# A change to a kernel

A Trainium2 kernel in raw Bass. Each change is traced through the code before it is run; then its result is given, and at the end why.

## The inputs

The reference program's inputs, by name, type and shape:

~~~text
x: float32 [3125, 256]
src: int32 [50000]
dst: int32 [50000]
L0_gnn_W1: float32 [256, 512]
L0_gnn_b1: float32 [512]
L0_gnn_W2: float32 [512, 512]
L0_gnn_b2: float32 [512]
L0_gnn_W3: float32 [512, 512]
L0_gnn_b3: float32 [512]
L0_gnn_Wfc: float32 [512, 256]
L0_gnn_bfc: float32 [256]
L0_ffn_gate_w: float32 [256, 8]
L0_ffn_gate_b: float32 [8]
L0_ffn_w1: float32 [8, 256, 1024]
L0_ffn_b1: float32 [8, 1024]
L0_ffn_w2: float32 [8, 1024, 256]
L0_ffn_b2: float32 [8, 256]
~~~

## The kernel

This version passes the check below. Parts that the changes do not touch are left out, as marked.

~~~python
from contextlib import ExitStack
import numpy as np
import concourse.bass as bass
from concourse import mybir
F32 = mybir.dt.float32
F32R = mybir.dt.float32r
F16 = mybir.dt.float16
I32 = mybir.dt.int32
U32 = mybir.dt.uint32
ALU = mybir.AluOpType
ACT = mybir.ActivationFunctionType
AX = mybir.AxisListType
RMAX = bass.bass_isa.ReduceOp.max
P = 128
N = 3125
D = 256
H = 512
NT = -(-N // P)
# ... lines 19 to 25 stand in the diff
KEYW = 1024
# ... lines 27 to 40 stand in the diff
CUTS = (0, 2, 8, NT)
NPIECE = len(CUTS) - 1
LT = 2
NG = -(-NT // LT)
GN = LT * P
NE = 8
F = 1024
FM = F // P
C = -(-5 * N // (4 * NE))
CE = C + C % 2
SLOTS = NE * C
ROW = D + 2
ST = -(-C // P)
FMAX = float(np.finfo(np.float32).max)
def build(nc, io):
# ... lines 56 to 58 left out
    with ExitStack() as ctx:
        def sb(name, shape, dt):
            return ctx.enter_context(nc.sbuf_tensor(name, shape, dt))
        def sem(name):
            return ctx.enter_context(nc.semaphore(name))
        t = {}
        at_at = -(-nc.sbuf_base // 32) * 32
        t["AT"] = sb("AT", [P, NT, NP], F16)
        work_at = -(-nc.sbuf_base // 32) * 32
        t["work"] = sb("work", [P, 13312], F32)
# ... lines 69 to 71 left out
        t["agg_parts"] = [[over_work(f"agg_{name}_{slot}", word + n * 4 * P, [4, P])
                           for n, name in enumerate(("hi", "lo"))] for slot, word in enumerate((12288, 4608, 8704))]
        t["ident"] = sb("ident", [P, P], F32)
        t["ident16"] = sb("ident16", [P, P], F16)
        for name, shape, dt in (
            ("stats", [P, NT, 6], F32), ("mean_var", [P, NT, 2], F32), ("rstd", [P, NT], F32),
# ... lines 78 to 93 left out
        t["x2_dram"] = nc.dram_tensor("x2_dram", (N, D), F32).ap()
        t["slots_out"] = nc.dram_tensor("slots_out", (SLOTS, D), F32).ap()
# ... lines 96 to 98 left out
        free_words, at = t["AT"][:, :, :].rearrange("p t n -> p (t n)").bitcast(F32), 0
        t["free"] = {}
        for name, words, pattern, sizes in (
            ("x2", NT * D, "p (t d) -> p t d", dict(t=NT)),
            ("wfc", 4 * D, "p (k n) -> p k n", dict(k=4)), ("bfc", D, None, {}),
            ("gate_w", 2 * NE, "p (k e) -> p k e", dict(k=2)), ("gate_b", NE, None, {}),
            ("xnt", 2 * 2 * P, "p (r k m) -> p r k m", dict(r=2, k=2)), ("junk", D, None, {}),
            ("w1_in", 2 * 2 * F, "p (r k f) -> p r k f", dict(r=2, k=2)), ("w2_in", FM * D, "p (k d) -> p k d", dict(k=FM)),
            ("w1_hi_0", 2 * F, "r", [2, F]), ("w1_lo_0", 2 * F, "r", [2, F]), ("w1_hi_1", 2 * F, "r", [2, F]),
            ("w1_lo_1", 2 * F, "r", [2, F]), ("w2_hi", FM * D, "r", [FM, D]), ("w2_lo", FM * D, "r", [FM, D]),
            ("hid_full", 3 * CE, "p (r c) -> p r c", dict(r=3)), ("y_st", ST * D, "p (s d) -> p s d", dict(s=ST)),
            ("b2", NE * D, "p (e d) -> p e d", dict(e=NE)),
# ... lines 111 to 122 left out
        assert at <= NT * NP // 2
        w2_at = at_at + 4 * w2_word
        t["wfc_parts"] = [nc.alloc_sbuf_tensor_at(f"wfc_{name}", [P, 4, D], F32R, offset=w2_at + n * 16 * D)
                          for n, name in enumerate(("hi", "lo"))]
        t["h3t_parts"] = [[nc.alloc_sbuf_tensor_at(f"h3t_{name}_{slot}", [P, 4, P], F32R,
                                                   offset=w2_at + 32 * D + (2 * slot + n) * 16 * P)
                           for n, name in enumerate(("hi", "lo"))] for slot in range(2)]
        assert 8 * D + 16 * P <= 2 * FM * D
        for name in ("tri", "ones"):
            t["free"][name] = t["free"][name].bitcast(F16)
        t["free"]["b1_rows"] = t["free"]["b1_rows"][0:NE * FM, :]
        adjacency(nc, io, t, E, EFULL, EREST)
        convolutions(nc, io, t)
        experts(nc, io, t)
def adjacency(nc, io, t, E, EFULL, EREST):
    with ExitStack() as ctx:
        def sb(name, shape, dt):
            return ctx.enter_context(nc.sbuf_tensor(name, shape, dt))
        def sem(name):
            return ctx.enter_context(nc.semaphore(name))
# ... lines 143 to 152 stand in the diff
        key_f, low_f, win_f = (prep_f[:, n * ET:(n + 1) * ET] for n in range(5, 8))
        o = 8 * ET
        win_ids = prep_f[:, o:o + NW]
        tile_no = prep_f[:, o + NW:o + NW + 8]
        wmin = prep_f[:, o + NW + 8:o + NW + 12]
        wmax = prep_f[:, o + NW + 12:o + NW + 16]
        o += NW + 16
        from_lo = prep_f[:, o:o + NW * ETB].rearrange("p (w b) -> p w b", b=ETB)
        to_hi = prep_f[:, o + NW * ETB:o + 2 * NW * ETB].rearrange("p (w b) -> p w b", b=ETB)
        o += 2 * NW * ETB
        reach = prep_f[:, o:o + 2 * NW * ETB].rearrange("p (w b) -> p w b", b=ETB)
        reach_1 = prep_f[:, o + 2 * NW * ETB:o + 2 * NW * ETB + 2 * NW]
# ... lines 165 to 173 stand in the diff
        root = sb("root", [P, NT], F32)
# ... lines 175 to 182 stand in the diff
        x_blank = sem("x_blank")
        x_in = sem("x_in")
        pool_step = sem("pool_step")
        consts_set = sem("consts_set")
        dve_step = sem("dve_step")
        fields_set = sem("fields_set")
        turned = sem("turned")
        keys_set = sem("keys_set")
        reach_set = sem("reach_set")
        reach_max = sem("reach_max")
        ranges_set = sem("ranges_set")
        oh_ready = sem("oh_ready")
        oh_free = sem("oh_free")
        win_ready = sem("win_ready")
# ... lines 197 to 203 stand in the diff
        @block.sync
        def _(sp):
            sp.wait_ge(edges_blank, 2)
            for name, ints in (("dst", dst_i), ("src", src_i)):
                full = EFULL // P * P
                sp.dma_start(ints[:, 0:full].rearrange("p (b e) -> p b e", e=P),
                             io[name][0:full * P].rearrange("(b p e) -> p b e", p=P, e=P)).then_inc(edges_in, 16)
                sp.dma_start(ints[0:EFULL - full, full:full + P],
                             io[name][full * P:EFULL * P].rearrange("(p e) -> p e", e=P)).then_inc(edges_in, 16)
                sp.dma_start(ints[EFULL - full:EFULL - full + 1, full:full + EREST],
                             io[name][EFULL * P:E].rearrange("(p e) -> p e", p=1)).then_inc(edges_in, 16)
            sp.wait_ge(x_blank, 1)
            sp.dma_start(x_all[:, 0:NT - 1, :],
                         io["x"][0:(NT - 1) * P, :].rearrange("(t p) d -> p t d", p=P)).then_inc(x_in, 16)
            sp.dma_start(x_all[0:LAST, NT - 1, :], io["x"][(NT - 1) * P:N, :]).then_inc(x_in, 16)
        @block.gpsimd
        def _(pool):
            pool.memset(dst_i[:, 3 * P:4 * P], NOWHERE).then_inc(edges_blank, 1)
            pool.memset(src_i[:, 3 * P:4 * P], NOWHERE).then_inc(edges_blank, 1)
            pool.memset(x_all[:, NT - 1, :], 0.0).then_inc(x_blank, 1)
            pool.memset(ident[:, :], 0.0).then_inc(pool_step, 1)
            pool.wait_ge(pool_step, 1)
            pool.affine_select(out=ident[:, :], in_=ident[:, :], compare_op=ALU.not_equal, fill=1.0, base=0,
                               pattern=[[-1, P]], channel_multiplier=1).then_inc(pool_step, 1)
            pool.wait_ge(pool_step, 2)
            pool.tensor_copy(ident16[:, :], ident[:, :]).then_inc(consts_set, 1)
            pool.iota(win_ids, [[1, NW]], base=0, channel_multiplier=0,
                      allow_small_or_imprecise_dtypes=True).then_inc(consts_set, 1)
            pool.iota(tile_no[:, 0:4], [[P, ETB]], base=1, channel_multiplier=1,
                      allow_small_or_imprecise_dtypes=True).then_inc(consts_set, 1)
            pool.iota(tile_no[:, 4:8], [[-P, ETB]], base=ET, channel_multiplier=-1,
                      allow_small_or_imprecise_dtypes=True).then_inc(consts_set, 1)
            pool.iota(iota16, [[1, WCOL]], base=0, channel_multiplier=0,
# ... lines 237 to 255 stand in the diff
            def then(ins):
                done[0] += 1
# ... lines 258 to 277 stand in the diff
                                       ALU.is_ge, ALU.mult))
                dve.scalar_tensor_tensor(out=reach[:, 0:NW, b], in0=win_ids, scalar=wmax[:, b:b + 1],
                                         in1=to_hi[:, :, b], op0=ALU.is_le, op1=ALU.mult)
# ... lines 281 to 300 stand in the diff
            tile = dve.alloc_register("dve_edge_tile")
            range_regs = [dve.alloc_register(f"dve_range_{n}") for n in range(2 * WPT)]
            dve.reg_mov(slot, 0)
# ... lines 304 to 335 stand in the diff
                then(dve.tensor_tensor(newton[:, :], r[:, :], r[:, :], ALU.mult))
                then(dve.scalar_tensor_tensor(out=newton[:, :], in0=newton[:, :], scalar=-0.5, in1=value[:, :],
                                              op0=ALU.mult, op1=ALU.mult))
                then(dve.scalar_tensor_tensor(out=r[:, :], in0=newton[:, :], scalar=1.5, in1=r[:, :],
                                              op0=ALU.add, op1=ALU.mult))
        @block.scalar
        def _(act):
            act.sem_inc(turn_out, 1)
# ... lines 344 to 352 stand in the diff
                act.wait_ge(turn_ready, d * TURNS + i + 1)
                into = AT[:, d:d + 1, :] if isinstance(d, int) else AT[:, bass.ds(d, 1), :]
                act.activation(into[:, :, i * TBLK * P:(i * TBLK + k) * P].rearrange("p a n -> p (a n)"),
                               turn_ps[:, i % 2, 0:k * P], ACT.Copy).then_inc(turn_out, 1)
# ... lines 357 to 364 stand in the diff
                for half in range(2):
                    destinations(pair * 2 + (half + 1), 1 - half)
            for i in range(TURNS):
                turned_out(NT - 1, i)
            act.wait_ge(roots_set, 1)
            act.activation(root[:, :], deg[:, :], ACT.Sqrt).then_inc(roots_set, 1)
# ... lines 371 to 377 stand in the diff
                    pe.wait_ge(keys_set, n)
# ... lines 379 to 408 stand in the diff
                if i == 0:
                    pe.wait_ge(win_out, (d + 1) * WPT)
                pe.wait_ge(turn_out, d * TURNS + max(i - 1, 0) + 1)
                for k in range(min(TBLK, NT - i * TBLK)):
# ... lines 413 to 432 stand in the diff
            return ctx.enter_context(nc.semaphore(name))
        AT, work, ident, ident16 = t["AT"], t["work"], t["ident"], t["ident16"]
        mean_var, rstd, dinv, logits = t["mean_var"], t["rstd"], t["dinv"], t["logits"]
        scale, stats2, mean_var2, var2, root2, rstd2, newton2 = (
            t[name] for name in ("scale", "stats2", "mean_var2", "var2", "root2", "rstd2", "newton2"))
        h_dram, agg_dram = t["h_dram"], t["agg_dram"]
        h_in = work[:, 0:3200].rearrange("p (t f) -> p t f", t=NT)
        parts = [work[:, a:a + 3200].bitcast(F16).rearrange("p (c t f) -> p c t f", c=2, t=NT)
                 for a in (3200, 6400)]
        agg_st = work[:, 9600:9600 + N]
        w_hi, w_lo = t["w_parts"]
        agg_parts = t["agg_parts"]
        bias = work[:, 4096:4096 + H]
        w_in = work[:, 4608:4608 + 2 * H].rearrange("p (k n) -> p k n", k=2)
        agg_in = [work[:, a:a + 4 * GN].rearrange("p (k n) -> p k n", k=4) for a in range(5632, 5632 + 3 * 4 * GN, 4 * GN)]
        y_ring = work[:, 9728:9728 + 2 * H].rearrange("p (r n) -> p r n", r=2)
        h_ring = work[:, 9728 + 2 * H:9728 + 5 * H].rearrange("p (r n) -> p r n", r=3)
# ... lines 450 to 455 left out
        banks = ctx.enter_context(nc.psum_tensor("banks", [P, 8, 512], F32))
# ... lines 457 to 479 left out
        first = [sum(KF[:layer]) for layer in range(4)]
# ... lines 481 to 486 left out
        block = ctx.enter_context(nc.Block())
        @block.sync
        def _(sp):
            stored = 0
            for layer, k in enumerate(KF):
                for j in range(k):
                    n = first[layer] + j
# ... lines 494 to 506 left out
                    else:
                        for i, (a, b) in enumerate(zip(CUTS, CUTS[1:])):
                            if j == 0:
                                for place in range(3):
                                    sp.wait_ge(h_stored[place], 16 * len(range(place, (layer - 1) * NT + b, 3)))
# ... lines 512 to 514 left out
                def load_aggregates(g):
                    nonlocal chunks_in
                    a, b = g * GN, min(N, (g + 1) * GN)
                    while chunks_in < CH and CS[chunks_in] < b:
                        sp.wait_ge(agg_stored[chunks_in], 16 * first[layer + 1])
# ... lines 520 to 522 left out
                for j in range(k):
                    n = first[layer] + j
                    if n == first[layer] + k - 1:
# ... lines 526 to 528 left out
                        for half in range(k // 2):
                            halves = first[layer] // 2 + half
                            if half:
                                sp.wait_ge(w_lo_set, halves)
                            sp.dma_start(w_in, weights[layer][0].rearrange("(k p) n -> p k n", p=P)
                                         [:, 2 * half:2 * half + 2, :]).then_inc(w_landed, 16)
# ... lines 535 to 543 left out
                for g in range(NG + 3):
# ... lines 545 to 548 left out
                    if layer == 2 and g < NG:
                        tiles = range(g * LT, min(NT, (g + 1) * LT))
                        if tiles[-1] == NT - 1:
                            assert len(tiles) == 1
# ... lines 553 to 556 left out
                    if layer == 2 and g == 0:
                        sp.dma_start(wfc, io["L0_gnn_Wfc"].rearrange("(k p) n -> p k n", p=P)).then_inc(heads_landed, 16)
                        sp.dma_start(bfc, io["L0_gnn_bfc"].rearrange("(o n) -> o n", o=1)
                                     .to_broadcast([P, D])).then_inc(heads_landed, 16)
# ... lines 561 to 567 left out
                    if layer == 2 and g == 5:
                        sp.dma_start(z["b2"], io["L0_ffn_b2"].rearrange("(o e) d -> o (e d)", o=1)
                                     .to_broadcast([P, NE * D])).then_inc(t["b_landed"], 16)
# ... lines 571 to 591 left out
        def _(pool):
# ... lines 593 to 597 left out
            for layer, k in enumerate(KF):
# ... lines 599 to 602 left out
                for tile in range(NT if layer < 2 else NT + 3):
# ... lines 604 to 613 left out
                    if layer == 2 and tile >= 3:
# ... lines 615 to 617 left out
                        pool.tensor_tensor(x2[0:m, tile - 3, :], x2[0:m, tile - 3, :], bfc[0:m, :],
                                           ALU.add).then_inc(xb_set, 1)
# ... lines 620 to 623 left out
        def _(dve):
            done = [0]
            def then(ins):
                done[0] += 1
                ins.then_inc(conv_step, 1)
                dve.wait_ge(conv_step, done[0])
# ... lines 630 to 636 left out
            def residual(tile):
# ... lines 638 to 640 left out
                dve.tensor_tensor(x2[0:m, tile, :], banks[0:m, 4 + tile % 2, 0:D], x2[0:m, tile, :],
                                  ALU.add).then_inc(x2_set, 1)
                dve.wait_ge(x2_set, tile + 1)
                then(dve.bn_stats(stats2[0:m, tile, :], x2[0:m, tile, :]))
                then(dve.bn_aggr(mean_var2[0:m, tile, :], stats2[0:m, tile, :]))
                dve.tensor_scalar(var2[0:m, tile:tile + 1], mean_var2[0:m, tile, 1:2], 1e-5, None,
                                  ALU.add).then_inc(var_set, 1)
            def normed(tile):
# ... lines 649 to 654 left out
                then(dve.scalar_tensor_tensor(out=r, in0=a, scalar=1.5, in1=r, op0=ALU.add, op1=ALU.mult))
                dve.tensor_scalar(xn2[0:m, tile, 0:D], x2[0:m, tile, :], mean_var2[0:m, tile, 0:1], r,
# ... lines 657 to 659 left out
            for layer, k in enumerate(KF):
                for j in range(k):
                    n = first[layer] + j
                    for i, (a, b) in enumerate(zip(CUTS, CUTS[1:])):
                        dve.wait_ge(h_landed[i], landed(n, i))
                        if layer == 0:
                            for tile in range(a, b):
                                last = dve.tensor_scalar(h_in[:, tile, :], h_in[:, tile, :], mean_var[:, tile, 0:1],
                                                         rstd[:, tile:tile + 1], ALU.subtract, ALU.mult)
                            last.then_inc(norm_set, 1)
# ... lines 670 to 675 left out
                for half in range(k // 2):
                    halves = first[layer] // 2 + half + 1
                    dve.wait_ge(w_hi_set, halves)
                    dve.tensor_tensor(w_lo[:, 2 * half:2 * half + 2, :], w_in,
                                      w_hi[:, 2 * half:2 * half + 2, :].bitcast(F32), ALU.subtract).then_inc(w_lo_set, 1)
                aggregate_out(first[layer + 1] - 1, layer)
                dve.wait_ge(bias_landed, 16 * (layer + 1))
                for tile in range(NT + 4):
                    if tile < NT:
# ... lines 685 to 689 left out
                        if tile < 2:
                            for c in range(CH):
                                dve.wait_ge(agg_stored[c], 16 * first[layer + 1])
                        dve.scalar_tensor_tensor(out=y_ring[0:m, at % 2, :], in0=banks[0:m, tile % 2, :],
                                                 scalar=dinv[0:m, tile:tile + 1], in1=bias[0:m, :],
                                                 op0=ALU.mult, op1=ALU.add).then_inc(z_out, 1)
                    if layer < 2 and 1 <= tile <= NT:
# ... lines 697 to 699 left out
                        dve.tensor_reduce(peak[0:m, tile - 1:tile], h_ring[0:m, at % 3, :], AX.X,
# ... lines 701 to 716 left out
                if layer < 2:
                    dve.wait_ge(peak_set, (layer + 1) * NT)
                    dve.tensor_reduce(peak_1[:, :], peak[:, :], AX.X, ALU.max).then_inc(peak_row, 1)
                    dve.wait_ge(peak_found, layer + 1)
                    then(dve.tensor_scalar(expo[:, 0:1], peak_all[:, :].bitcast(I32), 23, None,
                                           ALU.logical_shift_right))
                    then(dve.tensor_scalar(expo[:, 1:2], expo[:, 0:1], -1.0, 268.0, ALU.mult, ALU.add))
                    then(dve.tensor_scalar(expo[:, 1:2], expo[:, 1:2], 253.0, None, ALU.min))
                    then(dve.tensor_scalar(expo[:, 2:3], expo[:, 1:2], -1.0, 254.0, ALU.mult, ALU.add))
                    dve.tensor_scalar(scale[:, layer + 1, :].bitcast(I32), expo[:, 1:3], 23, None,
                                      ALU.logical_shift_left).then_inc(scale_set, 1)
            dve.wait_ge(zeros_set, 2)
            for a, b, m in ((0, NT - 1, P), (NT - 1, NT, LAST)):
                dve.wait_ge(logit_ready, NT)
                dve.tensor_tensor(logits[0:m, a:b, :],
                                  banks[0:m, 7, a * NE:b * NE].rearrange("p (t e) -> p t e", e=NE),
                                  gate_b[0:m, :].rearrange("p (o e) -> p o e", o=1).to_broadcast([m, b - a, NE]),
                                  ALU.add).then_inc(conv_step, 1)
        @block.scalar
        def _(act):
# ... lines 737 to 745 left out
            def agg_high(layer, tile):
# ... lines 747 to 750 left out
                if tile < 3 and agg_parts[at % 3] is agg_parts[0]:
                    for c in range(CH):
                        act.wait_ge(agg_stored[c], 16 * first[layer + 1])
# ... lines 754 to 758 left out
            def turned_out(tile):
                m = rows(tile)
                act.wait_ge(h3_turned, tile + 1)
                if tile >= 2:
                    act.wait_ge(o_ready, tile - 1)
                act.activation(h3t_parts[tile % 2][0][:, :, 0:m],
                               banks[:, 2 + tile % 2, :].rearrange("p (k m) -> p k m", k=4)[:, :, 0:m],
                               ACT.Copy).then_inc(h3t_hi_set, 1)
# ... lines 767 to 779 left out
            for layer, k in enumerate(KF):
                if layer:
                    act.wait_ge(scale_set, layer)
                for j in range(k):
                    n = first[layer] + j
# ... lines 785 to 794 left out
                act.wait_ge(parts_set, NPIECE * first[layer + 1])
                for half in range(k // 2):
                    act.wait_ge(w_landed, 16 * (first[layer] // 2 + half + 1))
                    act.activation(w_hi[:, 2 * half:2 * half + 2, :], w_in, ACT.Copy).then_inc(w_hi_set, 1)
                aggregate_out(first[layer + 1] - 1, layer)
                agg_high(layer, 0)
                agg_high(layer, 1)
                for tile in range(NT + 5):
# ... lines 803 to 824 left out
                    if layer == 2:
# ... lines 826 to 828 left out
                        if 0 <= tile - 1 < NT:
                            turned_out(tile - 1)
# ... lines 831 to 835 left out
        def _(pe):
            def turn_h3(tile):
# ... lines 838 to 841 left out
                for kk in range(4):
                    mm = pe.transpose(banks[:, 2 + tile % 2, kk * P:kk * P + m],
                                      h_ring[0:m, (2 * NT + tile) % 3, kk * P:(kk + 1) * P], ident[0:m, 0:m])
                mm.then_inc(h3_turned, 1)
            def head(tile):
# ... lines 847 to 853 left out
                for kk in range(4):
                    for a, b in ((hi, wfc_hi), (hi, wfc_lo), (lo, wfc_hi)):
                        mm = pe.matmul(banks[0:m, 4 + tile % 2, 0:D], a[:, kk, 0:m], b[:, kk, :],
                                       start=(kk == 0 and a is hi and b is wfc_hi), stop=(kk == 3 and a is lo))
                mm.then_inc(o_ready, 1)
            def turn_xn(tile):
# ... lines 860 to 863 left out
                for kk in range(2):
                    mm = pe.transpose(banks[:, 6, (tile % 2) * 2 * P + kk * P:(tile % 2) * 2 * P + kk * P + m],
                                      xn2[0:m, tile, kk * P:(kk + 1) * P], ident[0:m, 0:m])
                mm.then_inc(xn_turned, 1)
            def gate(tile):
                m = rows(tile)
                pe.wait_ge(xnt_set, tile + 1)
                for kk in range(2):
                    mm = pe.matmul(banks[0:m, 7, tile * NE:(tile + 1) * NE], xnt[:, tile % 2, kk, 0:m],
                                   gate_w[:, kk, :], start=(kk == 0), stop=(kk == 1))
                mm.then_inc(logit_ready, 1)
            for layer, k in enumerate(KF):
                for j in range(k):
                    n = first[layer] + j
                    pe.wait_ge(parts_set, NPIECE * n + 1)
                    for c in range(CH):
# ... lines 880 to 882 left out
                        for part in range(2):
                            pe.matmul(banks[:, c, 0:CS[c + 1] - CS[c]], parts[n % 2][:, part, 0, :],
                                      AT[:, 0, CS[c]:CS[c + 1]], start=(part == 0), stop=False)
                    for i in range(NPIECE):
                        if i:
                            pe.wait_ge(parts_set, NPIECE * n + i + 1)
                        with pe.Fori(max(1, CUTS[i]), min(NT - 1, CUTS[i + 1])) as d:
                            for part in range(2):
                                for c in range(CH):
                                    pe.matmul(banks[:, c, 0:CS[c + 1] - CS[c]],
                                              parts[n % 2][:, part, bass.ds(d, 1), :].rearrange("p a f -> p (a f)"),
                                              AT[:, bass.ds(d, 1), CS[c]:CS[c + 1]].rearrange("p a n -> p (a n)"),
                                              start=False, stop=False)
                    for c in range(CH):
                        for part in range(2):
                            mm = pe.matmul(banks[:, c, 0:CS[c + 1] - CS[c]], parts[n % 2][:, part, NT - 1, :],
                                           AT[:, NT - 1, CS[c]:CS[c + 1]], start=False, stop=(part == 1))
                        mm.then_inc(agg_ready, 1)
                pe.wait_ge(agg_out_act, first[layer + 1] * nact)
                pe.wait_ge(agg_out_dve, first[layer + 1] * ndve)
                pe.wait_ge(w_lo_set, first[layer + 1] // 2)
                for tile in range(NT if layer < 2 else NT + 5):
                    if tile < NT:
# ... lines 906 to 911 left out
                        for kk in range(k):
                            for a, b in ((hi, w_hi), (hi, w_lo), (lo, w_hi)):
                                mm = pe.matmul(banks[0:m, tile % 2, :], a[:, kk, 0:m], b[:, kk, :],
                                               start=(kk == 0 and b is w_hi and a is hi),
                                               stop=(kk == k - 1 and a is lo))
                        mm.then_inc(z_ready, 1)
# ... lines 918 to 921 left out
def experts(nc, io, t):
    with ExitStack() as ctx:
        def sem(name):
            return ctx.enter_context(nc.semaphore(name))
        work, ident, logits, z = t["work"], t["ident"], t["logits"], t["free"]
# ... lines 927 to 934 left out
        back = xn2[:, :, 0:D]
        a = 2 * FM * CE + 4 * CE
        xs = [work[:, a + n * ST * ROW:a + (n + 1) * ST * ROW].rearrange("p (s d) -> p s d", s=ST) for n in range(2)]
        after_xn = xn2.rearrange("p t d -> p (t d)")[:, 0:4 * ST * D].rearrange("p (n s d) -> p n s d", n=4, s=ST)
# ... lines 939 to 942 left out
        def small(*shape, dt=F32):
# ... lines 944 to 946 left out
            v = work[:, lo:lo + n]
# ... lines 948 to 950 left out
        top, total, inv, idx8, pos, kept, place, token, target = (small(NT) for _ in range(9))
        hot16 = small(NT * NE // 2).bitcast(F16)
# ... lines 953 to 955 left out
        banks = ctx.enter_context(nc.psum_tensor("expert_banks", [P, 8, 512], F32))
        consts_set, pool_step, gate_step = sem("ffn_consts_set"), sem("ffn_pool_step"), sem("gate_step")
# ... lines 958 to 981 left out
        block = ctx.enter_context(nc.Block())
        @block.sync
        def _(sp):
# ... lines 985 to 1015 left out
            flag = sp.value_load(t["bad_i"][0:1, 0:1], min_val=0, max_val=1)
# ... lines 1017 to 1023 left out
        def _(pool):
# ... lines 1025 to 1027 left out
            pool.iota(e_less, [[0, NT], [1, NE]], base=-NE, channel_multiplier=0,
                      allow_small_or_imprecise_dtypes=True).then_inc(consts_set, 1)
            pool.iota(token, [[P, NT]], base=SLOTS, channel_multiplier=1,
                      allow_small_or_imprecise_dtypes=True).then_inc(consts_set, 1)
            pool.memset(finite[:, :], 0.0).then_inc(consts_set, 1)
            pool.iota(nobody[:, :], [[P, ST]], base=N, channel_multiplier=1,
                      allow_small_or_imprecise_dtypes=True).then_inc(consts_set, 1)
# ... lines 1035 to 1037 left out
            pool.memset(ones, 1.0).then_inc(consts_set, 1)
            pool.wait_ge(pool_step, 2)
            pool.affine_select(out=e_valid[:, NT - 1, :], in_=e_valid[:, NT - 1, :], compare_op=ALU.is_ge, fill=1.0,
                               base=LAST - 1, pattern=[[0, NE]], channel_multiplier=-1).then_inc(consts_set, 1)
            pool.affine_select(out=tri, in_=tri, compare_op=ALU.is_ge, fill=0.0, base=0, pattern=[[1, P]],
                               channel_multiplier=-1).then_inc(consts_set, 1)
            pool.wait_ge(target_set, 4)
            for tile in range(NT):
                m = rows(tile)
                pool.indirect_dma_start(
                    out=slots_in[:, :], out_offset=bass.IndirectOffsetOnAxis(ap=scatter_idx[0:m, tile:tile + 1], axis=0),
# ... lines 1049 to 1052 left out
            def fetch(e):
# ... lines 1054 to 1056 left out
                for s in range(ST):
                    m = slot_rows(s)
                    pool.indirect_dma_start(
                        out=x_rows[0:m, e % 2, s, :], out_offset=None, in_=x2_dram[:, :],
                        in_offset=bass.IndirectOffsetOnAxis(ap=token_idx[0:m, e % 2, s:s + 1], axis=0),
# ... lines 1062 to 1067 left out
            for e in range(NE):
                if e + 1 < NE:
                    fetch(e + 1)
                for s in range(ST):
                    m = slot_rows(s)
                    pool.wait_ge(out_rows_set, ST * e + s + 1)
                    pool.indirect_dma_start(
                        out=io["out"][:, :],
                        out_offset=bass.IndirectOffsetOnAxis(ap=token_idx[0:m, e % 2, s:s + 1], axis=0),
# ... lines 1077 to 1081 left out
            flag = pool.value_load(t["bad_i"][0:1, 0:1], min_val=0, max_val=1)
            with pool.If(flag > 0):
                pool.wait_ge(y_stored, 32 * NE)
                pool.wait_ge(out_rows_out, 16 * ST * NE)
                for tile in range(NT):
                    m = rows(tile)
                    pool.indirect_dma_start(
                        out=back[0:m, tile, :], out_offset=None, in_=slots_out[:, :],
                        in_offset=bass.IndirectOffsetOnAxis(ap=gather_idx[0:m, tile:tile + 1], axis=0),
                    ).then_inc(gathered[tile], 16)
        @block.vector
        def _(dve):
            done = [0]
            def then(ins):
                done[0] += 1
                ins.then_inc(gate_step, 1)
                dve.wait_ge(gate_step, done[0])
# ... lines 1099 to 1108 left out
            dve.wait_ge(consts_set, 7)
            then(dve.tensor_tensor(cand, eq, e_less, ALU.mult))
            then(dve.tensor_reduce(idx8, cand, AX.X, ALU.min))
            dve.tensor_tensor(hot, e_valid, by_expert(idx8), ALU.is_equal).then_inc(hot_set, 1)
# ... lines 1113 to 1124 left out
            dve.tensor_scalar(xn2[:, :, D], token, float(1 - SLOTS), None, ALU.add).then_inc(target_set, 1)
            dve.tensor_copy(xn2[:, :, D + 1], weight[:, :]).then_inc(target_set, 1)
            dve.tensor_scalar(gather_idx[:, :], place, float(SLOTS - 1), None, ALU.min).then_inc(target_set, 1)
# ... lines 1128 to 1140 left out
            def tokens_of(e):
# ... lines 1142 to 1152 left out
                dve.tensor_tensor(token_idx[:, e % 2, :], slot_token[:, :], nobody[:, :], ALU.add).then_inc(token_idx_set, 1)
# ... lines 1154 to 1158 left out
            for e in range(NE):
                for m in range(FM):
# ... lines 1161 to 1164 left out
                    if m < 4:
                        half = slice(m // 2 * FM // 2, (m // 2 + 1) * FM // 2)
                        if m == 0:
                            dve.wait_ge(t["w2_landed"], 16 * (e + 1))
                        if m % 2 == 0:
                            dve.tensor_copy(w2_hi[:, half, :], w2_in[:, half, :]).then_inc(w2_hi_set, 1)
# ... lines 1171 to 1181 left out
                for s in range(ST):
                    m = slot_rows(s)
                    dve.wait_ge(y_ready, e * ST + s + 1)
                    dve.tensor_tensor(y_st[0:m, s, :], banks[0:m, 5 + s % 2, 0:D], b2[0:m, e, :],
                                      ALU.add).then_inc(y_out, 1)
# ... lines 1187 to 1194 left out
                    dve.scalar_tensor_tensor(out=out_rows[0:m, e % 2, s, :], in0=y_st[0:m, s, :],
                                             scalar=xs[e % 2][0:m, s, D + 1:D + 2], in1=x_rows[0:m, e % 2, s, :],
                                             op0=ALU.mult, op1=ALU.add).then_inc(out_rows_set, 1)
# ... lines 1198 to 1202 left out
            dve.tensor_scalar(bad[:, 0:1], finite_1[:, :], -1.0, 1.0, ALU.mult, ALU.add).then_inc(bad_row, 1)
# ... lines 1204 to 1207 left out
            with dve.If(flag > 0):
# ... lines 1209 to 1216 left out
                for tile in range(NT):
# ... lines 1218 to 1229 left out
                    dve.sem_inc(sum_set, 1)
# ... lines 1231 to 1262 left out
        def _(pe):
            pe.wait_ge(t["b_landed"], 32)
            pe.transpose(banks[:, 5, 0:NE * FM], b1_rows, ident[0:NE * FM, 0:NE * FM]).then_inc(b1_turned, 1)
            pe.wait_ge(consts_set, 7)
            pe.wait_ge(hot_set, 1)
            pe.matmul(banks[:, 7, 0:NT * NE], tri, hot16, start=True, stop=False, skip_group_check=True)
            for back_by in range(1, NT):
                mm = pe.matmul(banks[:, 7, back_by * NE:NT * NE], ones, hot16[:, 0:(NT - back_by) * NE],
                               start=False, stop=(back_by == NT - 1), skip_group_check=True)
            mm.then_inc(counted, 1)
            def turn_slots(e):
                pe.wait_ge(xs_landed[e % 2], 32 * (e // 2 + 1))
                for k in range(2):
                    if e:
                        pe.wait_ge(xst_lo_set, 2 * (e - 1) + k + 1)
                    for s in range(ST):
                        m = slot_rows(s)
                        mm = pe.transpose(banks[:, k, s * P:s * P + m], xs[e % 2][0:m, s, k * P:(k + 1) * P],
                                          ident[0:m, 0:m])
                    mm.then_inc(xs_turned, 1)
            turn_slots(0)
            for e in range(NE):
# ... lines 1285 to 1289 left out
                for m in range(FM):
# ... lines 1291 to 1293 left out
                    for k in range(2):
                        for a, b in ((w1_hi, xst_hi), (w1_hi, xst_lo), (w1_lo, xst_hi)):
                            mm = pe.matmul(banks[:, 2 + g % 3, 0:CE], a[:, k, m * P:(m + 1) * P], b[:, k, :],
                                           start=(k == 0 and a is w1_hi and b is xst_hi),
                                           stop=(k == 1 and a is w1_lo))
                    mm.then_inc(hid_ready, 1)
# ... lines 1300 to 1304 left out
                for s in range(ST):
# ... lines 1306 to 1309 left out
                    for k in range(FM):
                        if s == 0:
                            pe.wait_ge(hid_lo_set, e * FM + k + 1)
                        for a, b in ((hid_hi, w2_hi), (hid_hi, w2_lo), (hid_lo, w2_hi)):
                            mm = pe.matmul(banks[0:m, 5 + s % 2, 0:D], a[:, k, s * P:s * P + m], b[:, k, :],
                                           start=(k == 0 and a is hid_hi and b is w2_hi),
                                           stop=(k == FM - 1 and a is hid_lo))
                    mm.then_inc(y_ready, 1)
# ... lines 1318 to 1333 left out
~~~

## The check

Each version is built for the chip and then run in the instruction-level simulator with its race detector on. The run must end, and the outputs must be finite and agree with the reference within bounds. A version can fail by a data race, a semaphore race, a deadlock, NaN or inf, wrong values, a read of memory that it has not written, or a refusal by the build. The simulator fills memory that was never written with NaN and refuses most reads of bytes that still belong to an earlier tile.

## Change 1, to the kernel above

~~~diff
--- before.py
+++ after.py
@@ -19,7 +19,7 @@
 assert NT % 2 == 1
 NP = NT * P
 LAST = N - (NT - 1) * P
-WD = 32
+WD = 16
 NW = NP // WD
 WPT = P // WD
 WCOL = NT * WD
@@ -27,14 +27,13 @@
 ETB = 4
 ET = ETB * P
 NOWHERE = 4095
-GT = 4
-HT = 2
+RING = 8
+WBUF = 4
 OHW = WCOL + P
 TBLK = 4
 TURNS = -(-NT // TBLK)
-PIECES = [range(2 * q, min(2 * q + 2, TURNS)) for q in range(WPT)]
-MAXGROUPS = ET // GT
-MAXSTEPS = 2 * NW * MAXGROUPS
+assert TURNS < WPT
+MAXSTEPS = NW * ET
 KF = (D // P, H // P, H // P)
 CH = 7
 CS = [c * N // CH for c in range(CH + 1)]
@@ -143,10 +142,17 @@
         AT, work, ident, ident16 = t["AT"], t["work"], t["ident"], t["ident16"]
         stats, mean_var, rstd, dinv = t["stats"], t["mean_var"], t["rstd"], t["dinv"]
         counts = work[:, 0:3200].bitcast(F16).rearrange("p (r s d) -> p r s d", r=2, s=NT)
-        row_sums = work[:, 3200:6400].rearrange("p (s d) -> p s d", s=NT)
-        one_hots = work[:, 6400:6400 + GT * OHW // 2].bitcast(F16).rearrange("p (g c) -> p g c", g=GT)
-        x_all = AT[:, :, :].rearrange("p t n -> p (t n)").bitcast(F32)[:, NT * NP // 2 - NT * D:].rearrange(
-            "p (t d) -> p t d", t=NT)
+        o = 3200
+        one_hots = work[:, o:o + RING * OHW // 2].bitcast(F16).rearrange("p (g c) -> p g c", g=RING)
+        o += RING * OHW // 2
+        edges = work[:, o:o + 2 * ET].rearrange("p (t k) -> p t k", k=2)
+        o += 2 * ET
+        iota16 = work[:, o:o + WCOL // 2].bitcast(F16)
+        o += WCOL // 2
+        zero16 = work[:, o:o + WCOL // 2].bitcast(F16)
+        o += WCOL // 2
+        x_all = work[:, o:o + NT * D].rearrange("p (t d) -> p t d", t=NT)
+        assert o + NT * D <= 13312
         prep = AT[:, :, :].rearrange("p t n -> p (t n)").bitcast(I32)
         dst_i, src_i, key_i, low_i, tmp_i = (prep[:, n * ET:(n + 1) * ET] for n in range(5))
         prep_f = AT[:, :, :].rearrange("p t n -> p (t n)").bitcast(F32)
@@ -165,9 +171,6 @@
         reach_all = prep_f[:, o + 2 * NW * ETB + 2 * NW:o + 2 * NW * ETB + 4 * NW]
         lo_f = prep_f[:, o + 2 * NW * ETB + 4 * NW:o + 2 * NW * ETB + 5 * NW]
         n_f = prep_f[:, o + 2 * NW * ETB + 5 * NW:o + 2 * NW * ETB + 6 * NW]
-        n_i = prep[:, o + 2 * NW * ETB + 6 * NW:o + 2 * NW * ETB + 7 * NW]
-        edges = work[:, 8256:8256 + 2 * ET].rearrange("p (t k) -> p t k", k=2)
-        iota16 = work[:, 9280:9280 + WCOL // 2].bitcast(F16)
         win_keys = sb("win_keys", [P, NW], F32)
         ranges = sb("ranges", [P, NW, 2], I32)
         deg = sb("deg", [P, NT], F32)
@@ -175,8 +178,9 @@
         vroot = sb("vroot", [P, NT], F32)
         var = sb("var", [P, NT], F32)
         newton = sb("newton", [P, NT], F32)
-        win_ps = ctx.enter_context(nc.psum_tensor("win_ps", [P, 2, 1024], F32))
+        win_ps = ctx.enter_context(nc.psum_tensor("win_ps", [P, WBUF, 512], F32))
         turn_ps = ctx.enter_context(nc.psum_tensor("turn_ps", [P, 2, TBLK * P], F32))
+        deg_ps = ctx.enter_context(nc.psum_tensor("deg_ps", [P, 512], F32))
         prep_ps = ctx.enter_context(nc.psum_tensor("prep_ps", [P, 512], F32))
         edges_blank = sem("edges_blank")
         edges_in = sem("edges_in")
@@ -197,7 +201,7 @@
         win_out = sem("win_out")
         turn_ready = sem("turn_ready")
         turn_out = sem("turn_out")
-        summed = sem("summed")
+        deg_added = sem("deg_added")
         stats_set = sem("stats_set")
         roots_set = sem("roots_set")
         block = ctx.enter_context(nc.Block())
@@ -237,19 +241,9 @@
                       allow_small_or_imprecise_dtypes=True).then_inc(consts_set, 1)
             pool.iota(win_keys[:, :], [[KEYW, NW]], base=0, channel_multiplier=0,
                       allow_small_or_imprecise_dtypes=True).then_inc(consts_set, 1)
+            pool.memset(zero16, 0.0).then_inc(consts_set, 1)
             pool.wait_ge(reach_set, 1)
             pool.partition_all_reduce(reach_all, reach_1, P, RMAX).then_inc(reach_max, 1)
-            pool.sem_inc(summed, 1)
-            pool.wait_ge(win_out, WPT)
-            pool.tensor_copy(row_sums, counts[:, 0, :, :]).then_inc(summed, 1)
-            def add(i, half):
-                pool.wait_ge(win_out, (i * 2 + half + 2) * WPT)
-                pool.wait_ge(summed, i * 2 + half + 2)
-                pool.tensor_tensor(row_sums, row_sums, counts[:, 1 - half, :, :], ALU.add).then_inc(summed, 1)
-            with pool.Fori(0, NT // 2 - 1) as i:
-                for half in range(2):
-                    add(i, half)
-            add(NT // 2 - 1, 0)
         @block.vector
         def _(dve):
             done = [0]
@@ -258,20 +252,20 @@
                 ins.then_inc(dve_step, 1)
                 dve.wait_ge(dve_step, done[0])
             dve.wait_ge(edges_in, 96)
-            then(dve.tensor_scalar(key_i, dst_i, 5, 10, ALU.logical_shift_right, ALU.logical_shift_left))
-            then(dve.tensor_scalar(tmp_i, src_i, 7, 5, ALU.logical_shift_right, ALU.logical_shift_left))
+            then(dve.tensor_scalar(key_i, dst_i, 4, 10, ALU.logical_shift_right, ALU.logical_shift_left))
+            then(dve.tensor_scalar(tmp_i, src_i, 7, 4, ALU.logical_shift_right, ALU.logical_shift_left))
             then(dve.tensor_tensor(key_i, key_i, tmp_i, ALU.bitwise_or))
             then(dve.tensor_scalar(tmp_i, dst_i, WD - 1, None, ALU.bitwise_and))
             then(dve.tensor_tensor(key_i, key_i, tmp_i, ALU.bitwise_or))
             then(dve.tensor_scalar(low_i, src_i, P - 1, None, ALU.bitwise_and))
-            then(dve.tensor_scalar(tmp_i, dst_i, 5, None, ALU.logical_shift_right))
+            then(dve.tensor_scalar(tmp_i, dst_i, 4, None, ALU.logical_shift_right))
             dve.tensor_copy(key_f, key_i).then_inc(fields_set, 1)
             dve.tensor_copy(low_f, low_i).then_inc(fields_set, 1)
             then(dve.tensor_copy(win_f, tmp_i))
             wins = win_f.rearrange("p (b e) -> p b e", b=ETB)
             then(dve.tensor_reduce(wmin, wins, AX.X, ALU.min))
             then(dve.tensor_reduce(wmax, wins, AX.X, ALU.max))
-            dve.wait_ge(consts_set, 6)
+            dve.wait_ge(consts_set, 7)
             for b in range(ETB):
                 dve.tensor_scalar(to_hi[:, :, b], win_ids, wmin[:, b:b + 1], tile_no[:, b:b + 1], ALU.is_ge, ALU.mult)
                 then(dve.tensor_scalar(from_lo[:, :, b], win_ids, wmin[:, b:b + 1], tile_no[:, 4 + b:5 + b],
@@ -281,20 +275,14 @@
                 then(dve.scalar_tensor_tensor(out=reach[:, NW:2 * NW, b], in0=win_ids, scalar=wmax[:, b:b + 1],
                                               in1=from_lo[:, :, b], op0=ALU.is_le, op1=ALU.mult))
             dve.tensor_reduce(reach_1, reach, AX.X, ALU.max).then_inc(reach_set, 1)
-            dve.wait_ge(x_in, 32)
-            for tile in range(NT):
-                dve.bn_stats(stats[:, tile, :], x_all[:, tile, :]).then_inc(stats_set, 1)
             for n, (field, kept) in enumerate(((key_f, 0), (low_f, 1))):
                 dve.wait_ge(turned, n + 1)
                 dve.tensor_copy(edges[:, :, kept], prep_ps[:, :]).then_inc(keys_set, 1)
             dve.wait_ge(reach_max, 1)
             then(dve.tensor_scalar(lo_f, reach_all[:, NW:2 * NW], -1.0, float(ET), ALU.mult, ALU.add))
             then(dve.tensor_tensor(n_f, reach_all[:, 0:NW], lo_f, ALU.subtract))
-            then(dve.tensor_scalar(n_f, n_f, 1.0, float(GT - 1), ALU.max, ALU.add))
-            then(dve.tensor_copy(n_i, n_f))
-            dve.tensor_scalar(ranges[:, :, 0], n_i, GT.bit_length() - 1, None, ALU.logical_shift_right).then_inc(ranges_set, 1)
-            then(dve.tensor_scalar(lo_f, lo_f, float(ET - GT), None, ALU.min))
-            dve.tensor_copy(ranges[:, :, 1], lo_f).then_inc(ranges_set, 1)
+            dve.tensor_scalar(ranges[:, :, 0], n_f, 1.0, None, ALU.max).then_inc(ranges_set, 1)
+            dve.tensor_scalar(ranges[:, :, 1], lo_f, float(ET - 1), None, ALU.min).then_inc(ranges_set, 1)
             dve.wait_ge(ranges_set, 2)
             dve.wait_ge(keys_set, 2)
             slot = dve.alloc_register("dve_slot")
@@ -304,32 +292,32 @@
             with dve.Fori(0, NT) as d:
                 dve.load(range_regs, ranges[0:1, bass.ds(d * WPT, WPT), :].rearrange("p w r -> p (w r)"))
                 for q in range(WPT):
-                    n = dve.snap(range_regs[2 * q], min_val=1, max_val=MAXGROUPS)
+                    n = dve.snap(range_regs[2 * q], min_val=1, max_val=ET)
                     dve.reg_mov(tile, range_regs[2 * q + 1])
                     with dve.Fori(0, n):
                         c = dve.snap(slot, min_val=0, max_val=MAXSTEPS)
-                        first = dve.snap(tile, min_val=0, max_val=ET - GT)
-                        for g in range(GT):
-                            if g % HT == 0:
-                                dve.wait_ge(oh_free, c + (g // HT + 1))
-                            dve.tensor_scalar(one_hots[:, g, 0:WCOL], iota16, win_keys[:, bass.ds(d * WPT + q, 1)],
-                                              edges[:, bass.ds(first + g, 1), 0], ALU.add, ALU.is_equal)
-                            last = dve.tensor_scalar(one_hots[:, g, WCOL:OHW], iota16[:, 0:P],
-                                                     edges[:, bass.ds(first + g, 1), 1], None, ALU.is_equal)
-                            if g % HT == HT - 1:
-                                last.then_inc(oh_ready, 1)
-                        dve.reg_add(slot, slot, GT // HT)
-                        dve.reg_add(tile, tile, GT)
+                        now = dve.snap(tile, min_val=0, max_val=ET - 1)
+                        place = c & (RING - 1)
+                        dve.wait_ge(oh_free, c + 1)
+                        dve.tensor_scalar(one_hots[:, bass.ds(place, 1), 0:WCOL].rearrange("p a c -> p (a c)"), iota16,
+                                          win_keys[:, bass.ds(d * WPT + q, 1)], edges[:, bass.ds(now, 1), 0],
+                                          ALU.add, ALU.is_equal)
+                        dve.tensor_scalar(one_hots[:, bass.ds(place, 1), WCOL:OHW].rearrange("p a c -> p (a c)"),
+                                          iota16[:, 0:P], edges[:, bass.ds(now, 1), 1], None,
+                                          ALU.is_equal).then_inc(oh_ready, 1)
+                        dve.reg_add(slot, slot, 1)
+                        dve.reg_add(tile, tile, 1)
+            dve.wait_ge(x_in, 32)
+            for tile in range(NT):
+                dve.bn_stats(stats[:, tile, :], x_all[:, tile, :]).then_inc(stats_set, 1)
             dve.wait_ge(stats_set, NT)
             for tile in range(NT):
                 last = dve.bn_aggr(mean_var[:, tile, :], stats[:, tile, :])
             then(last)
             then(dve.tensor_scalar(var[:, :], mean_var[:, :, 1], 1e-5, None, ALU.add))
-            dve.wait_ge(summed, NT)
-            then(dve.tensor_reduce(deg[:, :], row_sums, AX.X, ALU.add))
-            dve.wait_ge(win_out, NT * WPT)
-            then(dve.tensor_reduce(newton[:, :], counts[:, 0, :, :], AX.X, ALU.add))
-            dve.tensor_tensor(deg[:, :], deg[:, :], newton[:, :], ALU.add).then_inc(roots_set, 1)
+            dve.wait_ge(deg_added, NT)
+            dve.tensor_reduce(deg[:, :], deg_ps[:, 0:WCOL].rearrange("p (s d) -> p s d", d=WD), AX.X,
+                              ALU.add).then_inc(roots_set, 1)
             dve.wait_ge(roots_set, 3)
             for value, r in ((var, rstd), (deg, dinv)):
                 then(dve.reciprocal(r[:, :], (vroot if r is rstd else root)[:, :]))
@@ -344,9 +332,9 @@
             def window_out(d, half, q):
                 act.wait_ge(win_ready, d * WPT + q + 1)
                 if not isinstance(d, int) and q == 0:
-                    act.wait_ge(summed, d)
+                    act.wait_ge(deg_added, d)
                 act.activation(counts[:, half, :, q * WD:(q + 1) * WD],
-                               win_ps[:, q % 2, 0:WCOL].rearrange("p (s d) -> p s d", d=WD),
+                               win_ps[:, q % WBUF, 0:WCOL].rearrange("p (s d) -> p s d", d=WD),
                                ACT.Copy).then_inc(win_out, 1)
             def turned_out(d, i):
                 k = min(TBLK, NT - i * TBLK)
@@ -357,8 +345,8 @@
             def destinations(d, half):
                 for q in range(WPT):
                     window_out(d, half, q)
-                    for i in PIECES[q]:
-                        turned_out(d - 1, i)
+                    if q < TURNS:
+                        turned_out(d - 1, q)
             for q in range(WPT):
                 window_out(0, 0, q)
             with act.Fori(0, NT // 2) as pair:
@@ -371,7 +359,7 @@
             act.activation(vroot[:, :], var[:, :], ACT.Sqrt).then_inc(roots_set, 1)
         @block.tensor
         def _(pe):
-            pe.wait_ge(consts_set, 6)
+            pe.wait_ge(consts_set, 7)
             for n, field in enumerate((key_f, low_f)):
                 pe.wait_ge(fields_set, n + 1)
                 if n:
@@ -379,30 +367,31 @@
                 for b in range(ETB):
                     mm = pe.transpose(prep_ps[:, b * P:(b + 1) * P], field[:, b * P:(b + 1) * P], ident[:, :])
                 mm.then_inc(turned, 1)
+            pe.matmul(deg_ps[:, 0:WCOL], ident16[:, :], zero16, start=True, stop=False,
+                      skip_group_check=True).then_inc(deg_added, 1)
             pe.wait_ge(ranges_set, 2)
-            pe.sem_inc(oh_free, GT // HT)
+            pe.sem_inc(oh_free, RING)
             slot = pe.alloc_register("pe_slot")
             range_regs = [pe.alloc_register(f"pe_range_{n}") for n in range(2 * WPT)]
             pe.reg_mov(slot, 0)
-            def group(q, first):
+            def step(q, first):
                 c = pe.snap(slot, min_val=0, max_val=MAXSTEPS)
-                for g in range(GT):
-                    if g % HT == 0:
-                        pe.wait_ge(oh_ready, c + (g // HT + 1))
-                    for a, b in ((0, 512), (512, WCOL)):
-                        mm = pe.matmul(win_ps[:, q % 2, a:b], one_hots[:, g, WCOL:OHW], one_hots[:, g, a:b],
-                                       start=(first and g == 0), stop=False, skip_group_check=True)
-                    if g % HT == HT - 1:
-                        mm.then_inc(oh_free, 1)
-                pe.reg_add(slot, slot, GT // HT)
+                place = c & (RING - 1)
+                pe.wait_ge(oh_ready, c + 1)
+                pe.matmul(win_ps[:, q % WBUF, 0:WCOL],
+                          one_hots[:, bass.ds(place, 1), WCOL:OHW].rearrange("p a c -> p (a c)"),
+                          one_hots[:, bass.ds(place, 1), 0:WCOL].rearrange("p a c -> p (a c)"),
+                          start=first, stop=False, skip_group_check=True).then_inc(oh_free, 1)
+                pe.reg_add(slot, slot, 1)
             def window(d, q, n):
-                if not (isinstance(d, int) and q < 2):
-                    pe.wait_ge(win_out, d * WPT + q - 1)
-                group(q, True)
+                if not (isinstance(d, int) and q < WBUF):
+                    pe.wait_ge(win_out, d * WPT + (q - WBUF + 1))
+                step(q, True)
                 with pe.If(n > 1):
                     with pe.Fori(1, n):
-                        group(q, False)
-                into = win_ps[:, q % 2, 0:WD] if isinstance(d, int) else win_ps[:, q % 2, bass.ds(d * WD, WD)]
+                        step(q, False)
+                into = (win_ps[:, q % WBUF, 0:WD] if isinstance(d, int)
+                        else win_ps[:, q % WBUF, bass.ds(d * WD, WD)])
                 pe.matmul(into, ident16[:, :], ident16[:, q * WD:(q + 1) * WD], start=False, stop=True,
                           skip_group_check=True).then_inc(win_ready, 1)
             def turn(d, half, i):
@@ -413,20 +402,28 @@
                     mm = pe.matmul(turn_ps[:, i % 2, k * P:(k + 1) * P], counts[:, half, i * TBLK + k, :],
                                    ident16[:, :], start=True, stop=True)
                 mm.then_inc(turn_ready, 1)
+            def add_degrees(half, q):
+                mm = pe.matmul(deg_ps[:, 0:WCOL], ident16[:, :], counts[:, half, :, q * WD:(q + 1) * WD],
+                               start=False, stop=False, skip_group_check=True)
+                if q == WPT - 1:
+                    mm.then_inc(deg_added, 1)
             def destinations(d, half):
                 pe.load(range_regs, ranges[0:1, bass.ds(d * WPT, WPT), :].rearrange("p w r -> p (w r)"))
-                n_of = [pe.snap(range_regs[2 * q], min_val=1, max_val=MAXGROUPS) for q in range(WPT)]
+                n_of = [pe.snap(range_regs[2 * q], min_val=1, max_val=ET) for q in range(WPT)]
                 for q in range(WPT):
                     window(d, q, n_of[q])
                     if not isinstance(d, int):
-                        for i in PIECES[q]:
-                            turn(d - 1, 1 - half, i)
+                        if q < TURNS:
+                            turn(d - 1, 1 - half, q)
+                        add_degrees(1 - half, q)
             destinations(0, 0)
             with pe.Fori(0, NT // 2) as pair:
                 for half in range(2):
                     destinations(pair * 2 + (half + 1), 1 - half)
             for i in range(TURNS):
                 turn(NT - 1, 0, i)
+            for q in range(WPT):
+                add_degrees(0, q)
 def convolutions(nc, io, t):
     with ExitStack() as ctx:
         def sem(name):
~~~

### Trace

1. The hunks in order.
 - WD 32→16. NT=25, NP=3200, NW=200, WPT=8, WCOL=400.
 - GT, HT and PIECES go. RING=8, WBUF=4, TURNS=7, MAXSTEPS=200*512.
 - `one_hots`, `edges`, `iota16`, `zero16`, `x_all` are laid out in `work`. `row_sums` and `n_i` go.
 - PSUM: `win_ps` 4 banks, `turn_ps` 2, `deg_ps` 1, `prep_ps` 1.
 - Semaphore `summed` becomes `deg_added`.
 - Pool: the row sum loop goes, a memset of `zero16` arrives.
 - Vector: shifts, ranges, one-hot loop with a ring of 8, bn_stats moved to the end, `deg` from PSUM.
 - Scalar: `deg_added` wait, bank q % 4, turns at q < 7.
 - Tensor: deg zeroing, step, window, add_degrees.

2. Space in `work`, in words. `counts` 0..3200. OHW=528, so `one_hots` takes 8*264=2112, to 5312. `edges` 1024, to 6336. `iota16` 200, to 6536. `zero16` 200, to 6736. `x_all` 25*256=6400, to 13136 ≤ 13312. `counts` is [2,25,128] f16 = 6400 f16 = 3200 words. It fits. PSUM is 4+2+1+1=8 banks of 2 KiB. `iota16` is f16 with values to 399, exact; `iota16[:, 0:P]` reaches 127.

3. `prep` lives in AT: 8*512=4096, then NW+16=216 gives 4312, then 2*200*4=1600 gives 5912, `reach` 1600 gives 7512, then 6*200=1200 gives 8712. AT holds 25*3200/2=40000 words. Formerly x_all sat in the AT tail; now nothing there. AT is overwritten by Scalar's turned_out(0, i). Who still reads prep then? Vector reads lo_f and n_f before the second ranges_set. The order: Tensor waits `ranges_set` ≥ 2 before windows, so Scalar's first turned_out follows windows of d=1, after ranges. The last reads of prep_f: `ranges` writes. Pool's all-reduce precedes. Closed.

4. Keys. dst>>4 <<10 | src>>7 <<4 | dst&15. src tile up to 24, times 16 plus 15 = 399 < 1024. NOWHERE=4095: dst>>4 = 255, key 255*1024+..., src 31*16=496+15: 511 <1024. Window 255 exceeds 199, so never matched. Max key 255*1024+1023 = 262143 < 2^24, exact. The one-hot compares iota16+win_keys with key: window w at 1024w; iota+1024w up to 199*1024+399=204175, exact in fp32. Previous shift 5 gave windows 127, max; same pattern. The one-hot column order is s*16+dlow, matching `(s d)` with d=WD. Is the first op's shift pair on the same int type as before? Yes.

5. Ranges. Reach: hi = max over tiles of tile_no up to ET; tile_no = 1+p+128b. edges' tile index is also b*128+p: transposing field[:, b*P..] puts column e onto partition and partition p into column b*P+p. Consistent with unpadded dst layout [p, b, e], where "tile" (b,p) is 128 sorted edges. from_lo = ET - t; lo_f = ET - max = the smallest t. n_f = hi - lo_f. For an empty window reach 0 gives lo_f=512, n_f=-512, so n=1 and lo=min(512,511)=511. Tile 511 is then examined; a key mismatch gives zeros. Fine: the window has no matching edges. For a nonempty window the tiles are lo..lo+n-1 ≤ 511.

6. The ranges writes: `dve.tensor_scalar(ranges[:, :, 0], n_f, 1.0, None, ALU.max)` writes fp32 to int32 with values integral. n_f waited for by then. The second reads lo_f, which was complete earlier. In the old code the clamp wrote lo_f again with `then`; now it is not rewritten. A max with an int32 output: does the arithmetic op convert? The old `tensor_copy(ranges, lo_f)` converted fp32 to int32; the Vector engine computes in fp32 and converts on write. `dve.tensor_scalar(gather_idx[:, :], place, float(SLOTS - 1), None, ALU.min)` elsewhere shows mixing. Legal.

 Register range: min 1 max 512 for n; MAXSTEPS=102400 for slot.

7. Vector's `tile` after the last trip: up to lo+n ≤ 512, but snapped only inside the loop, so `now` ≤ 511. `place = c & (RING - 1)` is an expression on a snapped value; bounds 0..7 presumably derived from the `&`. Does the builder know & bounds? The unseen expression library decides; the printed lines show no obstacle. `win_keys[:, bass.ds(d*WPT+q, 1)]` is as before.

8. Ring handshake. Tensor does sem_inc(oh_free, 8). Vector at step c waits oh_free ≥ c+1. Slot c needs step c-8 consumed: consumed count ≥ c-7, plus 8 = c+1. Correct. c=0: 8≥1. c=8: needs 9, one matmul done. Tensor waits oh_ready ≥ c+1, incremented by the second one-hot write only. Is the first tensor_scalar's write complete by then? The earlier code also issued unsignalled writes ahead of `last.then_inc`. The queue is strict FIFO and one instruction's drain follows another, and the Trainium skill's PSUM page says these queues are strict FIFO; completion of the second implies the first's in-order pipe. The same reliance stands in `last.then_inc(norm_set, 1)`. WAR on the slot: oh_free comes from a single matmul reading both halves. Closed. Both engines walk the same number of steps: Tensor n = 1 + (n-1).

 Semaphore values: oh_ready total. Each window has n steps. E is roughly up to 512*128 edges; about 400-odd live tiles plus overlap of 200 windows, perhaps 700 steps plus, but a step per tile rather than per group of 4 halves. Formerly groups of at least 1 with 2 increments each over 100 windows. Well inside any counter shown; the Trainium skill gives no limit here.

9. Window banks. Tensor window (d,q) uses bank q%4 and waits win_out ≥ d*8+q-3, that is the window 4 earlier (index d*8+q-4) is out. For d=1,q=0: win_out ≥5, index 4 in bank 0. Right. For d=0,q=3: no wait. For d=0,q=4: ≥1. `isinstance(d, int)` holds only for d=0. Start flag: one matmul with first_mm at `step(q, True)` covers 0:400 of the bank; later ones add. 400 fp32 ≤ 512. The identity add: win_ps column of source tile d, local cols; `bass.ds(d*WD, WD)` in 0..384+16=400. Here partition = source low (one_hots low as stationary), column = s*16+dlow... The key's s is src>>7, low is src&127, window is dst. The self-loop at s=d, src low = q*16+dlow: ident16[:, q*16:(q+1)*16]. Right. stop=True on the last.

10. Scalar window_out writes counts[half, :, q*16:(q+1)*16]. Before overwriting counts[half] for destination d (d≥1, q=0), destination d-2's readers must finish: turn(d-2) and add_degrees(d-2). Scalar waits `deg_added` ≥ d. deg_added: 1 for the zeroing, then +1 when add_degrees of destination k finishes at q==7, so after k: k+2. For d: need k=d-2, value d. Correct. d=1: ≥1, zeroing only; half 1 is unused. Turns of d-2: issued by Tensor earlier (q<7) than add_degrees q=7, and matmuls complete in order per the Trainium skill's TensorE page. Good.

11. Deadlock question: Scalar at d,q=0 waits deg_added ≥ d, which needs Tensor's add_degrees for d-2 at q=7 of destination d-1. Tensor reaches that without window d. At destination d-1 q=7 Tensor waits win_out for window (d-1,3), which Scalar issues, with turned_out(d-2, i) before it. Turned_out needs turn_ready, from Tensor at (d-1,i), after window (d-1,i). Tensor turn i for destination e=d-1 waits turn_out ≥ e*7+max(i-1,0)+1: with the initial increment of 1, i=0 demands e*7+1: all earlier ones out; i=1 demands e*7+1; i=2 demands e*7+2, that is turn 0 out. Scalar at (d,q) does window_out q, then turned_out(d-1,q). Window (d,q) ready, then turn q ready. No cycle: window q+4 needs window_out q, which precedes nothing unmet.
 Turn i==0 waits win_out ≥ (e+1)*8: all of destination e's windows out. At that point Tensor has issued window (d,0), which needed win_out ≥ 8d-3. Scalar needs to output windows (d-1,5..7) which are ready, between turned_out(d-2,5),(d-2,6), ready. Fine.

12. add_degrees(1-half,q) reads counts of d-1 at all q; the q=0 call follows turn(d-1,·,0), whose wait covers all 8 windows out. The tail: turns then add_degrees(0,q), NT-1=24 is in half 0: pair 11, half 1 gives d=24 into 1-half=0. Yes. turn at 24 waits win_out ≥ 200. deg_added final: 1+25=26; Vector's `dve.wait_ge(deg_added, NT)` waits 25! Destination k completes at k+2: destination 23 gives 25, destination 24 gives 26. So Vector may read deg_ps while add_degrees of destination 24 is still to come. Are increments double-checked: zeroing increments deg_added (1), destinations(0,0) does none since d is int, 12 trips of two destinations each add d-1 = 0..23 (24 increments → 25), tail +1 → 26. Thus waiting for 25 passes after destination 23.

13. Does another wait close it? Before the reduce, Vector waited x_in, stats_set and its own steps. Nothing from Tensor's tail. The reduce reads deg_ps bank while Tensor writes 8 matmuls into it: unordered.
 Is it perhaps that deg sums are per source, or destination? deg_ps[p, s*16+dlow] sums over destinations, all 25 required. So the read lacks destination 24's counts, or races. The race detector sees an unordered PE write and Vector read of the same bank. That is certain on every schedule since no wait orders them.

14. Remaining: win_out formerly waited by Vector with NT*WPT is gone along with counts reads. Roots: `roots_set` 3 = vroot, deg reduce, root; deg reduce and vroot increments: Scalar waits `roots_set` ≥1 then Sqrt(deg). The act.activation for vroot follows after waits left out; order as in the old code. consts_set 7: ident16, win_ids, tile_no twice, iota16, win_keys, zero16 = 7. x_all in `work`: memset by Pool then DMA; convolutions reuse comes after the block ends. PSUM deg_ps zeroing reads zero16 after consts_set 7. Sound.

15. The weightiest finding is the `deg_added` wait one short: counts 1 + 25 increments, wait at 25. Vector's read of `deg_ps` is unordered with the last eight accumulating matmuls, and would be met as a data race before any wrong value is compared.

Verdict before the run: it fails with a data race (chance of passing: 4 in 100).

### Result

The version failed with a data race.

~~~text
PsumBankConflict: PSUM bank conflict (core 0): DVE READ(deg_ps) and the earlier PE WRITE(deg_ps) both use PSUM bank 6, partitions 0-31, and nothing orders them: the earlier instruction is PE instruction #1622 and engine DVE is only synchronized with PE instructions through #1589.
Prior Instruction I-2713 :  PE Matmult out=[dt.float32@deg_ps_set:[[512, 128], [1, 400]]] in=[dt.float16@work_set+112:[[26624, 128], [128, 25], [1, 16]], dt.float16@ident16_set:[[128, 128], [1, 128]]] start_tensor_calc=False stop_tensor_calc=False tile_size=(128, 128) tile_position=(0, 0)  update:S[deg_added]++1
Current Instruction I-696 : DVE TensorReduce wait:S[deg_added]>=25 out=[dt.float32@deg_set:[[25, 128], [1, 25]]] in=[dt.float32@deg_ps_set:[[512, 128], [16, 25], [1, 16]]] op=AluOpType.add axis=AxisListType.X  update:S[roots_set]++1
~~~

## Trying a fix

Steps 12 and 13 found this fault: the message's DVE TensorReduce carries `S[deg_added]>=25`, and the unordered PE Matmult into `deg_ps`, bank 6, itself increments `deg_added`, as only the last `add_degrees(0, q)` of the tail can after that wait. The wait must count `NT + 1` increments.

~~~diff
--- before.py
+++ after.py
@@ -316,5 +316,5 @@
             then(last)
             then(dve.tensor_scalar(var[:, :], mean_var[:, :, 1], 1e-5, None, ALU.add))
-            dve.wait_ge(deg_added, NT)
+            dve.wait_ge(deg_added, NT + 1)
             dve.tensor_reduce(deg[:, :], deg_ps[:, 0:WCOL].rearrange("p (s d) -> p s d", d=WD), AX.X,
                               ALU.add).then_inc(roots_set, 1)
~~~

One increment from zeroing, 24 from the loop and one from the tail make 26, so the wait is reachable and passes only after the last write to `deg_ps`. Tensor's tail needs nothing that Vector does after this wait, so no cycle arises. Scalar's `act.wait_ge(deg_added, d)` already allows for the zeroing increment and stays. The remaining risk is a second fault, in the degree values or in the left-out lines, that the race hid. Chance of passing: 90 in 100.

The patched version passed the check.

The run confirms that the wait for `NT + 1` removes the reported race and that the outputs agree with the reference; the patched version was not run on a chip. The patch cures the fault and adds no more order than the sum needs, since `deg` must include the last destination. Nothing of the change is given up.

## Why change 1 failed

A reader that needs the complete sum in an accumulated bank must wait for the last write to it. Before the change NT was right: `summed` rose 25 times, for an initial increment and destinations 0 to 23. Vector reduced destination 24 itself after `dve.wait_ge(win_out, NT * WPT)`. The change moved that destination into Tensor's tail but kept NT.

The fault is not one of the simulator alone: on a chip the degrees can miss destination 24. If the accesses meet, the Trainium skill's PSUM page says the bank is not arbitrated: error `PSUM_COLLISION` is raised and colliding reads return wrong data. The failing version was not run on a chip.

The trace in hindsight. The verdict was right. Step 12 decided it by counting the increments against the wait, and step 13 found no other Vector wait covering the tail.

Step 14 is false where it says the `vroot` activation follows "after waits left out": the printed context puts it directly after the `root` activation, and the `act.wait_ge(roots_set, 1)` before them is printed. Step 8 is false where it speaks of a "group of 4 halves": a group was `GT` = 4 tiles, signalled in two halves of `HT` = 2.

Step 7 leans on the builder's bounds for `&`, and step 8 on a guess at the number of live tiles. Step 8 also argues from FIFO order that the unsignalled one-hot write has landed, though the page cited gives queue order only. The patched version keeps the ring, the indices and those writes, so the result settles these doubts for the build and the simulator, not for a chip.

To carry over. When a change alters which instructions raise a semaphore, total its increments up to the last write that the reader needs, any initial one and any tail included, and compare that count with the reader's wait.
